# A change to a kernel

A Trainium2 kernel in Tile. Each change is traced through the code before it is run; then its result is given, and at the end why.

## The inputs

From the reference program:

~~~python
kernel_name = 'mk_seq_postln_d1_jaxref_r8_7bf0c0'
~~~

The reference program's inputs, by name, type and shape:

~~~text
L0_attn_x: float32 [4, 1024, 128]
L0_attn_Wq: float32 [128, 128]
L0_attn_bq: float32 [128]
L0_attn_Wk: float32 [128, 128]
L0_attn_bk: float32 [128]
L0_attn_Wv: float32 [128, 128]
L0_attn_bv: float32 [128]
L0_attn_Wa: float32 [16, 128]
L0_attn_ba: float32 [16]
L0_attn_Wb: float32 [16, 128]
L0_attn_bb: float32 [16]
L0_attn_conv_q: float32 [128, 1, 4]
L0_attn_conv_k: float32 [128, 1, 4]
L0_attn_conv_v: float32 [128, 1, 4]
L0_attn_Wo: float32 [128, 128]
L0_attn_bo: float32 [128]
L0_ffn_in_proj_w: float32 [384, 128]
L0_ffn_in_proj_b: float32 [384]
L0_ffn_out_w: float32 [128, 128]
L0_ffn_out_b: float32 [128]
L0_ffn_gate_w: float32 [8, 128]
L0_ffn_gate_b: float32 [8]
L0_ffn_w1: float32 [8, 512, 128]
L0_ffn_b1: float32 [8, 512]
L0_ffn_w2: float32 [8, 128, 512]
L0_ffn_b2: float32 [8, 128]
L0_ffn_ln1_g: float32 [128]
L0_ffn_ln1_b: float32 [128]
L0_ffn_ln2_g: float32 [128]
L0_ffn_ln2_b: float32 [128]
~~~

## The kernel

This version passes the check below. Lines that stand in the diff are not repeated here, as marked.

~~~python
from contextlib import ExitStack
import concourse.bass as bass
import concourse.tile as tile
from concourse import mybir
from concourse._compat import with_exitstack
from concourse.masks import make_identity
F32 = mybir.dt.float32
AF = mybir.ActivationFunctionType
ALU = mybir.AluOpType
AX = mybir.AxisListType
ADD, SUB, MUL = ALU.add, ALU.subtract, ALU.mult
P = 128
B, N, C = 4, 1024, 128
H, DH = 16, 8
HD = DH // 2
# ... lines 16 to 29 stand in the diff
    const = ctx.enter_context(tc.tile_pool(name="const", bufs=1))
    pa = ctx.enter_context(tc.tile_pool(name="pa", bufs=1))
    pr = ctx.enter_context(tc.tile_pool(name="pr", bufs=1))
    pl = ctx.enter_context(tc.tile_pool(name="pl", bufs=1))
    psum = ctx.enter_context(
        tc.tile_pool(name="psum", bufs=2, space=bass.MemoryType.PSUM)
    )
    dram = ctx.enter_context(
# ... lines 38 to 44 stand in the diff
    make_identity(nc, ident)
    wqkv = ct([P, 3, C], "wqkv")
    nc.sync.dma_start(wqkv, d["wqkvT"])
    bqkv = ct([P, 3], "bqkv")
    nc.sync.dma_start(bqkv, d["bqkv"])
    cw = ct([P, 3, KC], "cw")
    nc.sync.dma_start(cw, d["cw"])
    wab0 = ct([P, 2, H], "wab0")
    nc.sync.dma_start(wab0, d["wabT"])
    bab = ct([P, 2], "bab")
    nc.sync.dma_start(bab, d["bab"])
    diag = ct([P, 3, KC, P], "diag")
    for i in range(3):
        for j in range(KC):
            nc.vector.tensor_scalar(
                diag[:, i, j, :], ident, cw[:, i, j : j + 1], None, MUL
            )
# ... lines 62 to 80 stand in the diff
    rows = {}
    for name in ("bo", "out_b", "ln1_g", "ln1_b", "ln2_g", "ln2_b"):
# ... lines 83 to 96 stand in the diff
        for name, t in rows.items():
# ... lines 98 to 123 stand in the diff
        xT = pa.tile([P, B, T], F32, tag="xT", name=f"xT{c}")
        nc.scalar.copy(xT, ps)
        z = pa.tile([P, 3, B, T + 3], F32, tag="z", name=f"z{c}", bufs=2)
        zs[c] = z
        for i in range(3):
            ps = psum.tile([P, B, T], F32, tag="pa", name=f"ps_z{c}_{i}")
            nc.tensor.matmul(ps, lhsT=wqkv[:, i, :], rhs=xT, start=True, stop=True)
            nc.scalar.activation(
                z[:, i, :, 2 : T + 2], ps, AF.Silu, bias=bqkv[:, i : i + 1]
            )
        zf = z.rearrange("p i b t -> p (i b) t")
        if c == 0:
            nc.gpsimd.memset(zf[:, :, 0:2], 0.0)
        else:
            before_z = zs[c - 1].rearrange("p i b t -> p (i b) t")
            nc.gpsimd.tensor_copy(zf[:, :, 0:2], before_z[:, :, T : T + 2])
            nc.gpsimd.tensor_copy(before_z[:, :, T + 2 : T + 3], zf[:, :, 2:3])
        if c == NCHUNK - 1:
            nc.gpsimd.memset(zf[:, :, T + 2 : T + 3], 0.0)
        ps = psum.tile([P, 2, T], F32, tag="pa", name=f"ps_g{c}")
        for b in range(B):
            for i in range(2):
                nc.tensor.matmul(
                    ps[32 * b : 32 * b + 32, i, :],
                    lhsT=wab[:, i, :, :],
                    rhs=xT[:, b, :],
# ... lines 150 to 166 stand in the diff
                nc.tensor.matmul(
                    ps,
                    lhsT=diag[:, i, j, :],
                    rhs=z[:, i, :, j : j + T],
# ... lines 171 to 357 stand in the diff
        return pl.tile(shape, F32, tag=name.rstrip("0123456789"), name=name, bufs=bufs)
    def layernorm(r, y):
        st = small([P, B, 6], "ln_st", 2)
        mv = small([P, B, 2], "ln_mv", 2)
        for s in range(B):
            nc.vector.bn_stats(st[:, s, :], r[:, s, :])
            nc.vector.bn_aggr(mv[:, s, :], st[:, s, :])
        rs = small([P, B], "ln_rs", 2)
        nc.gpsimd.tensor_tensor(rs, mv[:, :, 1], eps_ln, ADD)
        nc.gpsimd.tensor_tensor(rs, rs, neg_half, ALU.pow)
        nm = small([P, B], "ln_nm", 2)
        nc.vector.scalar_tensor_tensor(nm, mv[:, :, 0], -1.0, rs, MUL, MUL)
        for s in range(B):
            nc.scalar.activation(
                y[:, s, :],
                r[:, s, :],
                AF.Identity,
                bias=nm[:, s : s + 1],
                scale=rs[:, s : s + 1],
            )
# ... lines 378 to 407 stand in the diff
        transposed(x1, x1T, c, "x1T")
# ... lines 409 to 420 stand in the diff
                qkv[:, None, :, C : 2 * C].to_broadcast([P, 2, B, C]),
                MUL,
            )
            nc.vector.tensor_reduce(
                sc[:, s : s + 2],
                prod.rearrange("p s t (h e) -> p s t h e", e=DH),
                AX.X,
                ADD,
            )
        mx = small([P, B, H], f"mx{c}")
        nc.vector.tensor_reduce(
            mx, sc.rearrange("p s t h -> p s h t"), AX.X, ALU.max
        )
        nc.vector.tensor_tensor(
            sc, sc, mx[:, :, None, :].to_broadcast([P, B, B, H]), SUB
        )
        nc.scalar.activation(sc, sc, AF.Exp, scale=float(DH) ** -0.5)
        den = small([P, B, H], f"den{c}")
        nc.vector.tensor_reduce(den, sc.rearrange("p s t h -> p s h t"), AX.X, ADD)
        nc.vector.reciprocal(den, den)
        nc.vector.tensor_tensor(
            sc, sc, den[:, :, None, :].to_broadcast([P, B, B, H]), MUL
# ... lines 443 to 449 stand in the diff
                    sc[:, s + i, :, :, None].to_broadcast([P, B, H, DH]),
                    qkv[:, :, 2 * C : 3 * C].rearrange("p t (h e) -> p t h e", e=DH),
                    MUL,
                )
            gp.tensor_tensor(prod[:, :, 0:2], prod[:, :, 0:2], prod[:, :, 2:4], ADD)
            gp.tensor_tensor(cx[:, s : s + 2], prod[:, :, 0], prod[:, :, 1], ADD)
        cxT = tile2k(f"cxT{c}")
        transposed(cx, cxT, c, "cxT")
        x1b = tile2k(f"x1b{c}")
        gp.tensor_tensor(x1b, x1, row(rows["out_b"]), ADD)
        ps = psum.tile([P, B, C], F32, tag="pc", name=f"ps_ao{c}")
        for s in range(B):
            nc.tensor.matmul(
                ps[:, s, :], lhsT=cxT[:, s, :], rhs=out_w, start=True, stop=True
            )
        r2 = tile2k(f"r2_{c}")
        nc.vector.tensor_tensor(r2, ps, x1b, ADD)
        x2 = tile2k(f"x2_{c}", "x2", 2)
        layernorm(r2, x2)
        gp.tensor_tensor(x2, x2, row(rows["ln1_g"]), MUL)
# ... lines 470 to 476 stand in the diff
            )
        pb = small([P, B, E], f"pb{c}")
        nc.vector.tensor_tensor(
            pb, ps, gate_b[:, None, :].to_broadcast([P, B, E]), ADD
        )
        g4 = small([P, B], f"gm{c}")
        nc.vector.tensor_reduce(g4, pb, AX.X, ALU.max)
        nc.vector.tensor_tensor(pb, pb, g4[:, :, None].to_broadcast([P, B, E]), SUB)
        nc.scalar.activation(pb, pb, AF.Exp)
        g5 = small([P, B], f"gs{c}")
        nc.vector.tensor_reduce(g5, pb, AX.X, ADD)
        nc.vector.reciprocal(g5, g5)
        nc.vector.tensor_tensor(pb, pb, g5[:, :, None].to_broadcast([P, B, E]), MUL)
        gt_ = small([P, B, E, E], f"gt{c}")
        eq = small([P, B, E, E], f"eq{c}")
        other = pb[:, :, None, :].to_broadcast([P, B, E, E])
        own = pb[:, :, :, None].to_broadcast([P, B, E, E])
        nc.vector.tensor_tensor(gt_, other, own, ALU.is_gt)
        nc.vector.tensor_tensor(eq, other, own, ALU.is_equal)
        nc.vector.tensor_tensor(
            eq, eq, before[:, None, :, :].to_broadcast([P, B, E, E]), MUL
        )
        nc.vector.tensor_tensor(gt_, gt_, eq, ADD)
        cb = small([P, B, E], f"cb{c}", 2)
        nc.vector.tensor_reduce(cb, gt_, AX.X, ADD)
        nc.vector.tensor_scalar(cb, cb, 1.5, None, ALU.is_lt)
        nc.vector.tensor_tensor(cb, cb, pb, MUL)
        g6 = small([P, B], f"gd{c}")
        nc.vector.tensor_reduce(g6, cb, AX.X, ADD)
        nc.vector.reciprocal(g6, g6)
        nc.vector.tensor_tensor(cb, cb, g6[:, :, None].to_broadcast([P, B, E]), MUL)
        routed[c] = (x1, x2, x2T, cb)
# ... lines 509 to 522 stand in the diff
            )
# ... lines 524 to 540 stand in the diff
                    AF.Relu,
                    bias=b1[:, e, f : f + 1],
                )
                hs.append(h)
            ps = psum.tile([P, B, C], F32, tag="pc", name=f"ps_m{c}_{e}")
            for s in range(B):
                for f in range(NF):
# ... lines 548 to 554 stand in the diff
            m = tile2k(f"m{c}_{e}", "m", 2)
            nc.vector.tensor_tensor(
                m, ps, cb[:, :, e : e + 1].to_broadcast([P, B, C]), MUL
            )
            gp.tensor_tensor(acc, acc, m, ADD)
        y = tile2k(f"y{c}")
        layernorm(acc, y)
        gp.tensor_tensor(y, y, row(rows["ln2_g"]), MUL)
        gp.tensor_tensor(y, y, row(rows["ln2_b"]), ADD)
        gp.tensor_tensor(y, y, x1, ADD)
        res = tile2k(f"res{c}")
        layernorm(y, res)
        nc.sync.dma_start(
            out[:, c * T : (c + 1) * T, :].rearrange("b t c -> t b c"), res
        )
    project(0)
    project(1)
    prepare(0)
    load_layer_weights()
    for c in range(NCHUNK):
        if c + 2 < NCHUNK:
            project(c + 2)
        if c + 1 < NCHUNK:
            prepare(c + 1)
        if c > 0:
            attend(c - 1)
# ... lines 581 to 586 stand in the diff
def _arrays(i):
    import numpy as np
    i = {n.removeprefix("L0_"): np.asarray(v) for n, v in i.items()}
    def at(n):
        return i["attn_" + n]
    def ff(n):
        return i["ffn_" + n]
    def heads(v):
        return np.tile(np.repeat(v, 2), B)
    a = {
        "x": at("x"),
        "wqkvT": np.stack([at(n).T for n in ("Wq", "Wk", "Wv")], 1),
        "bqkv": np.stack([at(n) for n in ("bq", "bk", "bv")], 1),
# ... lines 600 to 608 stand in the diff
        "b1T": ff("b1").reshape(E, NF, P).transpose(2, 0, 1),
        "w2T": ff("w2").transpose(2, 0, 1).reshape(NF, P, E, C).transpose(1, 2, 0, 3),
        "b2": ff("b2"),
        "bo": at("bo"),
    }
    for n in ("out_b", "gate_b", "ln1_g", "ln1_b", "ln2_g", "ln2_b"):
        a[n] = ff(n)
    return {n: np.ascontiguousarray(v) for n, v in a.items()}
def kernel(**inputs):
    import concourse.bacc as bacc
    from concourse.bass_utils import run_bass_kernel_spmd
    nc = bacc.Bacc("TRN2", target_bir_lowering=False, num_devices=1)
    arrays, aps = {}, {}
    for n, v in _arrays(inputs).items():
        arrays[f"in_{n}"] = v
        aps[n] = nc.dram_tensor(
            f"in_{n}", v.shape, mybir.dt.from_np(v.dtype), kind="ExternalInput"
        ).ap()
    out = nc.dram_tensor("out", (B, N, C), F32, kind="ExternalOutput").ap()
    with tile.TileContext(nc) as tc:
        delta_moe_kernel(tc, aps, out)
    r = run_bass_kernel_spmd(nc, [arrays], core_ids=[0])
    return r.results[0]["out"]
~~~

## The check

Each version is built for the chip and then run in the instruction-level simulator with its race detector on. The run must end, and the outputs must be finite and agree with the reference within bounds. A version can fail by a data race, a semaphore race, a deadlock, NaN or inf, wrong values, a read of memory that it has not written, or a refusal by the build. The simulator fills memory that was never written with NaN and refuses most reads of bytes that still belong to an earlier tile. Tile gives a tile its slot at its first write; tiles of one tag take their slots in the order in which the code first writes them, while other ready work may be reordered; a deadlock over slots is found when the kernel is built.

## Change 1, to the kernel above

~~~diff
--- before.py
+++ after.py
@@ -16,14 +16,19 @@
 KC = 4
 T = 128
 NCHUNK = N // T
-J = 4
+J = 8
 NB = T // J
+BN = B * NB
 PAIRS = J * (J - 1) // 2
+ROWS = PAIRS + J
 SUBB = 4
+HALF = NB // 2
 E, F = 8, 512
 NF = F // P
 def pair(j, i):
     return j * (j - 1) // 2 + i
+def row_of(j):
+    return j * (j + 1) // 2
 @with_exitstack
 def delta_moe_kernel(ctx: ExitStack, tc: tile.TileContext, d: dict, out: bass.AP):
     nc = tc.nc
@@ -38,7 +43,7 @@
         tc.tile_pool(name="bounce", bufs=2, space=bass.MemoryType.DRAM)
     )
     def work(name):
-        return pr.tile([P, DH * T], F32, tag="work", name=name, bufs=4)
+        return pr.tile([P, 1536], F32, tag="work", name=name, bufs=3)
     def ct(shape, name):
         return const.tile(shape, F32, tag=name, name=name)
     ident = ct([P, P], "ident")
@@ -62,19 +67,17 @@
     wab = ct([P, 2, H, 2], "wab")
     for f in range(2):
         nc.vector.tensor_copy(wab[:, :, :, f], wab0)
-    ones = ct([P, P], "ones")
+    ones = ct([P, 32], "ones")
     nc.vector.memset(ones, 1.0)
     eps_ln = ct([P, 4], "eps_ln")
     nc.vector.memset(eps_ln, 1e-5)
     neg_half = ct([P, 4], "neg_half")
     nc.vector.memset(neg_half, -0.5)
-    w1 = ct([P, E, F], "w1")
-    w2 = ct([P, E, NF, C], "w2")
     b1 = ct([P, E, NF], "b1")
     b2 = ct([E, C], "b2")
-    wo = ct([P, DH, 2, C], "wo")
+    wo = ct([P, C], "wo")
     in_w = ct([P, 3 * C], "in_w")
-    in_b = ct([1, 3 * C], "in_b")
+    in_b = ct([P, 3 * C], "in_b")
     out_w = ct([P, C], "out_w")
     gate_w = ct([P, E], "gate_w")
     gate_b = ct([P, E], "gate_b")
@@ -83,14 +86,9 @@
         rows[name] = ct([P, C], name)
     before = ct([P, E, E], "before")
     def load_layer_weights():
-        nc.gpsimd.memset(wo, 0.0)
-        for b in range(B):
-            for f in range(2):
-                nc.sync.dma_start(
-                    wo[32 * b + f : 32 * b + 32 : 2, :, b % 2, :], d["woT"]
-                )
+        nc.sync.dma_start(wo, d["woT"])
         nc.sync.dma_start(in_w, d["in_wT"])
-        nc.sync.dma_start(in_b, d["in_b"])
+        nc.sync.dma_start(in_b, d["in_b"].partition_broadcast(P))
         nc.sync.dma_start(out_w, d["out_wT"])
         nc.sync.dma_start(gate_w, d["gate_wT"])
         nc.sync.dma_start(gate_b, d["gate_b"].partition_broadcast(P))
@@ -98,26 +96,55 @@
             nc.sync.dma_start(t, d[name].partition_broadcast(P))
         nc.sync.dma_start(b1, d["b1T"])
         nc.sync.dma_start(b2, d["b2"])
-        for e in range(E):
-            nc.sync.dma_start(w1[:, e, :], d["w1T"][:, e, :])
-            nc.sync.dma_start(w2[:, e, :, :], d["w2T"][:, e, :, :])
         nc.gpsimd.memset(before, 0.0)
         for e in range(1, E):
             nc.gpsimd.memset(before[:, e, 0:e], 1.0)
-    tinv = []
+    head_sum = ct([P, H, 2], "head_sum")
+    nc.gpsimd.memset(head_sum, 1.0)
+    nc.gpsimd.affine_select(
+        out=head_sum,
+        in_=head_sum,
+        compare_op=ALU.is_ge,
+        fill=0.0,
+        base=0,
+        pattern=[[-DH, H], [0, 2]],
+        channel_multiplier=1,
+    )
+    nc.gpsimd.affine_select(
+        out=head_sum,
+        in_=head_sum,
+        compare_op=ALU.is_ge,
+        fill=0.0,
+        base=DH - 1,
+        pattern=[[DH, H], [0, 2]],
+        channel_multiplier=-1,
+    )
+    spread = ct([P, B, H, DH], "spread")
+    nc.gpsimd.memset(spread, 0.0)
+    nc.gpsimd.affine_select(
+        out=spread,
+        in_=spread,
+        compare_op=ALU.not_equal,
+        fill=1.0,
+        base=0,
+        pattern=[[-32, B], [-2, H], [0, DH]],
+        channel_multiplier=1,
+    )
+    def spread_heads(ps, b, t):
+        nc.tensor.matmul(ps, lhsT=spread[:, b], rhs=t, start=True, stop=True)
+    decay = []
     for n in range(2):
-        t = ct([P, NB, J, J], f"tinv{n}")
+        t = ct([P, NB, J, J + 1], f"decay{n}")
         nc.gpsimd.memset(t, 0.0)
         for j in range(J):
-            nc.gpsimd.memset(t[:, :, j, j], 1.0)
-        tinv.append(t)
-    xts, zs, gates = {}, {}, {}
+            nc.gpsimd.memset(t[:, :, j, j + 1], 1.0)
+        decay.append(t)
+    zs, gates = {}, {}
     def project(c):
-        xt = pa.tile([P, B, C], F32, tag="xt", name=f"xt{c}", bufs=4)
+        xt = pa.tile([P, B, C], F32, tag="xt", name=f"xt{c}", bufs=2)
         nc.sync.dma_start(
             xt, d["x"][:, c * T : (c + 1) * T, :].rearrange("b t c -> t b c")
         )
-        xts[c] = xt
         ps = psum.tile([P, B, T], F32, tag="pa", name=f"ps_xT{c}")
         for b in range(B):
             nc.tensor.transpose(ps[:, b, :], xt[:, b, :], ident)
@@ -150,17 +177,23 @@
                     start=True,
                     stop=True,
                 )
-        g = pr.tile([P, 2, T], F32, tag="gates", name=f"gates{c}", bufs=3)
+        g = pr.tile([P, 2, T], F32, tag="gates", name=f"gates{c}", bufs=2)
         for i in range(2):
             nc.scalar.activation(
                 g[:, i, :], ps[:, i, :], AF.Sigmoid, bias=bab[:, i : i + 1]
             )
         gates[c] = g
     pre = {}
+    def over(t, m):
+        return t[:, None, :].to_broadcast([P, m, t.shape[-1]])
     def prepare(c):
+        gp = nc.gpsimd
         z = zs.pop(c)
-        bounce = dram.tile([3, B, P, T], F32, tag="bounce", name=f"bounce{c}")
-        rn = pr.tile([P, 2, T], F32, tag="rn", name=f"rn{c}")
+        bounce = dram.tile([5, B, P, T], F32, tag="bounce", name=f"bounce{c}", bufs=3)
+        def leave(i, t):
+            nc.sync.dma_start(bounce[i].rearrange("b c t -> c b t"), t)
+        rn = pr.tile([P, 2, T], F32, tag="rn", name=f"rn{c}", bufs=2)
+        ys = []
         for i in range(3):
             ps = psum.tile([P, B, T], F32, tag="pa", name=f"ps_c{c}_{i}")
             for j in range(KC):
@@ -171,187 +204,255 @@
                     start=(j == 0),
                     stop=(j == KC - 1),
                 )
-            y = pa.tile([P, B, T], F32, tag="conv", name=f"conv{c}_{i}", bufs=2)
+            y = pa.tile([P, B, T], F32, tag="conv", name=f"conv{c}_{i}", bufs=4)
+            ys.append(y)
             nc.scalar.activation(y, ps, AF.Silu)
-            nc.sync.dma_start(bounce[i].rearrange("b c t -> c b t"), y)
             if i < 2:
-                sq = pa.tile([P, B, T], F32, tag="conv", name=f"sq{c}_{i}", bufs=2)
+                sq = pa.tile([P, B, T], F32, tag="conv", name=f"sq{c}_{i}", bufs=4)
                 nc.scalar.activation(sq, y, AF.Square)
                 ps = psum.tile([P, T], F32, tag="pa", name=f"ps_n{c}_{i}")
                 for b in range(B):
                     nc.tensor.matmul(
                         ps[32 * b : 32 * b + 32, :],
-                        lhsT=ones[:, 0:32],
+                        lhsT=ones,
                         rhs=sq[:, b, :],
                         start=True,
                         stop=True,
                     )
                 nc.scalar.activation(rn[:, i, :], ps, AF.Sqrt)
-        q = pr.tile([P, HD, T], F32, tag="q", name=f"q{c}", bufs=2)
-        k = pr.tile([P, DH, T], F32, tag="k", name=f"k{c}", bufs=2)
-        v = pr.tile([P, HD, T], F32, tag="v", name=f"v{c}", bufs=2)
+        leave(0, ys[0])
+        nc.vector.tensor_scalar(rn, rn, 1e-6, None, ADD)
+        nc.vector.reciprocal(rn, rn)
+        a, bb = gates[c][:, 0, :], gates.pop(c)[:, 1, :]
+        av = a.rearrange("p (n j) -> p n j", j=J)
+        dt = decay[c % 2]
+        gp.tensor_copy(dt[:, :, 0, 0], av[:, :, 0])
+        for j in range(1, J):
+            gp.tensor_tensor(
+                dt[:, :, j, 0 : j + 1],
+                dt[:, :, j - 1, 0 : j + 1],
+                av[:, :, j : j + 1].to_broadcast([P, NB, j + 1]),
+                MUL,
+            )
+        nb = pr.tile([P, NB, J], F32, tag="nb", name=f"nb{c}")
+        gp.tensor_scalar(nb, bb.rearrange("p (n j) -> p n j", j=J), -1.0, None, MUL)
+        nbg = pr.tile([P, NB, J], F32, tag="nbg", name=f"nbg{c}")
+        gp.tensor_tensor(nbg, nb, dt[:, :, :, 0], MUL)
+        coef = pr.tile([P, NB, PAIRS], F32, tag="coef", name=f"coef{c}")
+        for j in range(1, J):
+            gp.tensor_tensor(
+                coef[:, :, pair(j, 0) : pair(j, j)],
+                dt[:, :, j, 1 : j + 1],
+                nb[:, :, j : j + 1].to_broadcast([P, NB, j]),
+                MUL,
+            )
+        def spread_by(out, t, y, name):
+            ps = psum.tile([P, B, T], F32, tag="pa", name=f"ps_{name}{c}")
+            for b in range(B):
+                spread_heads(ps[:, b, :], b, t)
+            nc.vector.tensor_tensor(out, ps, y, MUL)
+        def flat(t):
+            return t.rearrange("p n j -> p (n j)")
+        k = pa.tile([P, B, T], F32, tag="k", name=f"k{c}")
+        spread_by(k, rn[:, 1, :], ys[1], "rk")
+        leave(1, k)
+        x = pa.tile([P, 2, B, T], F32, tag="x", name=f"x{c}")
+        spread_by(x[:, 0], flat(nbg), k, "nbg")
+        spread_by(x[:, 1], bb, ys[2], "b")
+        kd = pa.tile([P, B, T], F32, tag="kd", name=f"kd{c}")
+        spread_by(kd, dt[:, :, J - 1, 1 : J + 1], k, "last")
+        leave(2, kd)
+        kv = k.rearrange("p b (n j) -> p (b n) j", j=J)
+        ps = psum.tile([P, NB * PAIRS], F32, tag="pa", name=f"ps_kk{c}")
+        for g in range(2):
+            kk = work(f"kk{c}_{g}")[:, 0 : BN // 2 * PAIRS]
+            kk = kk.rearrange("p (n q) -> p n q", q=PAIRS)
+            cut = slice(g * BN // 2, (g + 1) * BN // 2)
+            for j in range(1, J):
+                gp.tensor_tensor(
+                    kk[:, :, pair(j, 0) : pair(j, j)],
+                    kv[:, cut, 0:j],
+                    kv[:, cut, j : j + 1].to_broadcast([P, BN // 2, j]),
+                    MUL,
+                )
+            for m in range(2):
+                b = 2 * g + m
+                nc.tensor.matmul(
+                    ps[32 * b : 32 * b + 32, :],
+                    lhsT=head_sum,
+                    rhs=kk[:, m * NB : (m + 1) * NB, :],
+                    start=True,
+                    stop=True,
+                )
+        nl = coef.rearrange("p n q -> p (n q)")
+        nc.vector.tensor_tensor(nl, ps, nl, MUL)
+        nlc = pa.tile([P, B, NB * PAIRS], F32, tag="nlc", name=f"nlc{c}")
+        for b in range(B):
+            ps = psum.tile([P, NB * PAIRS], F32, tag="pa", name=f"ps_nl{c}_{b}")
+            spread_heads(ps, b, nl)
+            nc.scalar.copy(nlc[:, b, :], ps)
+        nlv = nlc.rearrange("p b (n q) -> p (b n) q", q=PAIRS)
+        xv = x.rearrange("p x b (n j) -> p x (b n) j", j=J)
+        for j in range(1, J):
+            t = work(f"row{c}_{j}")[:, 0 : 2 * BN * (j + 1)]
+            t = t.rearrange("p (x n i) -> p x n i", x=2, i=j + 1)
+            nc.scalar.copy(t[:, :, :, j], xv[:, :, :, j])
+            gp.tensor_tensor(
+                t[:, :, :, 0:j],
+                xv[:, :, :, 0:j],
+                nlv[:, None, :, pair(j, 0) : pair(j, j)].to_broadcast([P, 2, BN, j]),
+                MUL,
+            )
+            nc.vector.tensor_reduce(xv[:, :, :, j], t, AX.X, ADD)
+        leave(3, x[:, 0])
+        leave(4, x[:, 1])
+        def rows_of(i, n):
+            return bounce[i].rearrange("b (h e) t -> (b h) e t", e=n)
+        ks = pr.tile([P, DH, T], F32, tag="kd_r", name=f"kd_r{c}", bufs=2)
+        for f in range(2):
+            nc.sync.dma_start(ks[f::2], rows_of(2, DH))
+        w = work(f"w{c}")[:, 0 : DH * T].rearrange("p (e t) -> p e t", e=DH)
+        for f in range(2):
+            nc.sync.dma_start(w[f::2], rows_of(3, DH))
+        u0 = pr.tile([P, HD, T], F32, tag="u0", name=f"u0_{c}", bufs=2)
+        nc.sync.dma_start(u0, rows_of(4, HD))
+        wt = pr.tile([P, T, DH], F32, tag="wt", name=f"wt{c}", bufs=2)
+        nc.scalar.copy(wt.rearrange("p t e -> p e t"), w)
+        pre[c] = (dt, rn, bounce, ks, u0, wt)
+    def ring(name):
+        return psum.tile([P, HALF, HD * DH + HD * J], F32, tag="su", name=name)
+    current = [None]
+    found = {}
+    def recur(c):
+        dt, rn, bounce, ks, u0, wt = pre.pop(c)
+        if c == 0:
+            current[0] = ring("su_first")
+            nc.vector.memset(current[0][:, 0, 0 : HD * DH], 0.0)
+        st = pr.tile([P, NB, DH, HD], F32, tag="st", name=f"st{c}")
+        ut = pr.tile([P, T, HD], F32, tag="ut", name=f"ut{c}")
+        for n in range(NB):
+            if n % SUBB == 0:
+                z1 = pr.tile(
+                    [P, SUBB, HD, J, DH + 1], F32, tag="z1", name=f"z1_{c}_{n}", bufs=2
+                )
+                for m in range(SUBB):
+                    nc.scalar.copy(
+                        z1[:, m, :, :, DH], u0[:, :, (n + m) * J : (n + m + 1) * J]
+                    )
+            su = current[0]
+            here = su[:, n % HALF, :]
+            s = here[:, 0 : HD * DH].rearrange("p (d e) -> p d e", e=DH)
+            u = here[:, HD * DH :].rearrange("p (d j) -> p d j", j=J)
+            cut = slice(n * J, (n + 1) * J)
+            z1n = z1[:, n % SUBB]
+            nc.vector.tensor_tensor(
+                z1n[:, :, :, 0:DH],
+                s[:, :, None, :].to_broadcast([P, HD, J, DH]),
+                wt[:, None, cut, :].to_broadcast([P, HD, J, DH]),
+                MUL,
+            )
+            nc.vector.tensor_reduce(u, z1n, AX.X, ADD)
+            final = c == NCHUNK - 1 and n == NB - 1
+            if not final:
+                p3 = pr.tile(
+                    [P, HD, DH, J + 1], F32, tag="p3", name=f"p3_{c}_{n}", bufs=2
+                )
+                nc.vector.tensor_scalar(
+                    p3[:, :, :, J], s, dt[:, n, J - 1, 0:1], None, MUL
+                )
+                nc.vector.tensor_tensor(
+                    p3[:, :, :, 0:J],
+                    u[:, :, None, :].to_broadcast([P, HD, DH, J]),
+                    ks[:, None, :, cut].to_broadcast([P, HD, DH, J]),
+                    MUL,
+                )
+                if n % HALF == HALF - 1:
+                    current[0] = ring(f"su{c}_{n}")
+                nc.vector.tensor_reduce(
+                    current[0][:, (n + 1) % HALF, 0 : HD * DH].rearrange(
+                        "p (d e) -> p d e", e=DH
+                    ),
+                    p3,
+                    AX.X,
+                    ADD,
+                )
+            if n % HALF == HALF - 1:
+                m = n + 1 - HALF
+                nc.scalar.copy(
+                    st[:, m : m + HALF].rearrange("p n e d -> p n d e"),
+                    su[:, :, 0 : HD * DH].rearrange("p n (d e) -> p n d e", e=DH),
+                )
+                nc.scalar.copy(
+                    ut[:, m * J : (m + HALF) * J, :].rearrange(
+                        "p (n j) d -> p n d j", j=J
+                    ),
+                    su[:, :, HD * DH :].rearrange("p n (d j) -> p n d j", j=J),
+                )
+        found[c] = (dt, rn, bounce, st, ut)
+    outs = {}
+    def output(c):
+        gp = nc.gpsimd
+        dt, rn, bounce, st, ut = found.pop(c)
+        q = pr.tile([P, HD, T], F32, tag="q", name=f"q{c}")
         nc.sync.dma_start(q, bounce[0].rearrange("b (h e) t -> (b h) e t", e=HD))
+        k = pr.tile([P, DH, T], F32, tag="k_r", name=f"k_r{c}")
         for f in range(2):
             nc.sync.dma_start(
                 k[f::2], bounce[1].rearrange("b (h e) t -> (b h) e t", e=DH)
             )
-        nc.sync.dma_start(v, bounce[2].rearrange("b (h e) t -> (b h) e t", e=HD))
-        nc.vector.tensor_scalar(rn, rn, 1e-6, None, ADD)
-        nc.vector.reciprocal(rn, rn)
-        def over(t, m):
-            return t[:, None, :].to_broadcast([P, m, T])
-        gp = nc.gpsimd
-        gp.tensor_tensor(k, k, over(rn[:, 1, :], DH), MUL)
-        gp.tensor_tensor(q, q, over(rn[:, 0, :], HD), MUL)
-        a, bb = gates[c][:, 0, :], gates[c][:, 1, :]
-        def by_step(t):
-            return t.rearrange("p (n j) -> p j n", j=J)
-        av = by_step(a)
-        dp = pr.tile([P, PAIRS, NB], F32, tag="dp", name=f"dp{c}")
-        gt = pr.tile([P, T], F32, tag="gt", name=f"gt{c}", bufs=2)
-        gv = by_step(gt)
-        gp.tensor_copy(gv[:, 0, :], av[:, 0, :])
-        for j in range(1, J):
-            if j > 1:
-                gp.tensor_tensor(
-                    dp[:, pair(j, 0) : pair(j, j - 1), :],
-                    dp[:, pair(j - 1, 0) : pair(j - 1, j - 1), :],
-                    av[:, j : j + 1, :].to_broadcast([P, j - 1, NB]),
-                    MUL,
-                )
-            gp.tensor_copy(dp[:, pair(j, j - 1), :], av[:, j, :])
-            gp.tensor_tensor(gv[:, j, :], gv[:, j - 1, :], av[:, j, :], MUL)
-        nb = pr.tile([P, T], F32, tag="nb", name=f"nb{c}")
-        gp.tensor_scalar(nb, bb, -1.0, None, MUL)
-        nbv = by_step(nb)
-        nbg = pr.tile([P, T], F32, tag="nbg", name=f"nbg{c}")
-        gp.tensor_tensor(nbg, nb, gt, MUL)
-        dl = pr.tile([P, T], F32, tag="dl", name=f"dl{c}")
-        dlv = by_step(dl)
-        gp.tensor_copy(dlv[:, 0 : J - 1, :], dp[:, pair(J - 1, 0) : PAIRS, :])
-        gp.memset(dlv[:, J - 1, :], 1.0)
-        kg = pr.tile([P, DH, T], F32, tag="kg", name=f"kg{c}", bufs=2)
-        gp.tensor_tensor(kg, k, over(nbg, DH), MUL)
-        kd = pr.tile([P, DH, T], F32, tag="kd", name=f"kd{c}", bufs=2)
-        gp.tensor_tensor(kd, k, over(dl, DH), MUL)
-        kv = k.rearrange("p e (n j) -> p j n e", j=J)
-        nl = pr.tile([P, PAIRS, NB], F32, tag="nl", name=f"nl{c}")
-        for j in range(1, J):
-            kk = work(f"kk{c}_{j}")[:, 0 : (J - 1) * NB * DH]
-            kk = kk.rearrange("p (j n e) -> p j n e", j=J - 1, e=DH)
+        qt = pr.tile([P, T, HD], F32, tag="qt", name=f"qt{c}")
+        gp.tensor_tensor(
+            qt.rearrange("p t d -> p d t"), q, over(rn[:, 0, :], HD), MUL
+        )
+        qg = pr.tile([P, NB, J, HD], F32, tag="qg", name=f"qg{c}")
+        qtv = qt.rearrange("p (n j) d -> p n j d", j=J)
+        gp.tensor_tensor(
+            qg, qtv, dt[:, :, :, 0:1].to_broadcast([P, NB, J, HD]), MUL
+        )
+        utv = ut.rearrange("p (n j) d -> p n j d", j=J)
+        qu = pr.tile([P, NB, ROWS], F32, tag="qu", name=f"qu{c}")
+        for j in range(J):
+            t = work(f"qu{c}_{j}")[:, 0 : NB * (j + 1) * HD]
+            t = t.rearrange("p (n i d) -> p n i d", n=NB, d=HD)
             gp.tensor_tensor(
-                kk[:, 0:j],
-                kv[:, 0:j],
-                kv[:, j : j + 1].to_broadcast([P, j, NB, DH]),
+                t,
+                utv[:, :, 0 : j + 1, :],
+                qtv[:, :, j : j + 1, :].to_broadcast([P, NB, j + 1, HD]),
                 MUL,
             )
-            nc.vector.tensor_reduce(
-                nl[:, pair(j, 0) : pair(j, j), :], kk[:, 0:j], AX.X, ADD
-            )
-        gp.tensor_tensor(nl, nl, dp, MUL)
-        for j in range(1, J):
-            row = nl[:, pair(j, 0) : pair(j, j), :]
+            mine = qu[:, :, row_of(j) : row_of(j + 1)]
+            nc.vector.tensor_reduce(mine, t, AX.X, ADD)
+            gp.tensor_tensor(mine, mine, dt[:, :, j, 1 : j + 2], MUL)
+        o = pr.tile([P, DH, T], F32, tag="o", name=f"o{c}")
+        ov = o.rearrange("p e (n j) -> p n e j", j=J)
+        kv = k.rearrange("p e (n j) -> p n e j", j=J)
+        for j in range(J):
+            w = HD + j + 1
+            t = work(f"o{c}_{j}")[:, 0 : NB * DH * w]
+            t = t.rearrange("p (n e w) -> p n e w", n=NB, w=w)
             gp.tensor_tensor(
-                row, row, nbv[:, j : j + 1, :].to_broadcast([P, j, NB]), MUL
-            )
-        ti = tinv[c % 2]
-        tv = ti.rearrange("p n j i -> p j i n")
-        for j in range(1, J):
-            gp.tensor_copy(tv[:, j, 0:j, :], nl[:, pair(j, 0) : pair(j, j), :])
-            for m in range(1, j):
-                tmp = pr.tile([P, J, NB], F32, tag="subst", name=f"subst{c}_{j}_{m}")
-                gp.tensor_tensor(
-                    tmp[:, 0:m, :],
-                    tv[:, m, 0:m, :],
-                    nl[:, pair(j, m), None, :].to_broadcast([P, m, NB]),
-                    MUL,
-                )
-                gp.tensor_tensor(
-                    tv[:, j, 0:m, :], tv[:, j, 0:m, :], tmp[:, 0:m, :], ADD
-                )
-        pre[c] = (q, k, v, a, bb, gt, kg, kd, ti)
-    state = [None]
-    outs = {}
-    def recur(c):
-        q, k, v, a, bb, gt, kg, kd, ti = pre.pop(c)
-        if c == 0:
-            s = pr.tile([P, HD, DH], F32, tag="s_first", name="s_first", bufs=2)
-            nc.vector.memset(s, 0.0)
-            state[0] = s
-        start = state[0]
-        u = pr.tile([P, HD, T], F32, tag="u", name=f"u{c}", bufs=2)
-        for n in range(NB):
-            if n % SUBB == 0:
-                p1 = pr.tile(
-                    [P, SUBB, HD, J, DH + 1], F32, tag="p1", name=f"p1_{c}_{n}", bufs=2
-                )
-                cut = slice(n * J, (n + SUBB) * J)
-                nc.vector.tensor_tensor(
-                    p1[:, :, :, :, DH],
-                    v[:, :, cut].rearrange("p d (n j) -> p n d j", j=J),
-                    bb[:, cut]
-                    .rearrange("p (n j) -> p n j", j=J)[:, :, None, :]
-                    .to_broadcast([P, SUBB, HD, J]),
-                    MUL,
-                )
-            s = state[0]
-            cut = slice(n * J, (n + 1) * J)
-            p1n = p1[:, n % SUBB]
-            nc.vector.tensor_tensor(
-                p1n[:, :, :, 0:DH],
-                s[:, :, None, :].to_broadcast([P, HD, J, DH]),
-                kg[:, :, cut]
-                .rearrange("p e j -> p j e")[:, None, :, :]
-                .to_broadcast([P, HD, J, DH]),
+                t[:, :, :, 0:HD],
+                st,
+                qg[:, :, j : j + 1, :].to_broadcast([P, NB, DH, HD]),
                 MUL,
             )
-            w = pr.tile([P, HD, J], F32, tag="w", name=f"w{c}_{n}", bufs=3)
-            nc.vector.tensor_reduce(w, p1n, AX.X, ADD)
-            p3 = pr.tile([P, HD, DH, J + 1], F32, tag="p3", name=f"p3_{c}_{n}", bufs=3)
-            nc.vector.tensor_scalar(
-                p3[:, :, :, J], s, gt[:, (n + 1) * J - 1 : (n + 1) * J], None, MUL
-            )
-            p2 = pr.tile([P, HD, J, J], F32, tag="p2", name=f"p2_{c}_{n}", bufs=3)
-            nc.vector.tensor_tensor(
-                p2,
-                ti[:, n, None, :, :].to_broadcast([P, HD, J, J]),
-                w[:, :, None, :].to_broadcast([P, HD, J, J]),
+            gp.tensor_tensor(
+                t[:, :, :, HD:w],
+                kv[:, :, :, 0 : j + 1],
+                qu[:, :, None, row_of(j) : row_of(j + 1)].to_broadcast(
+                    [P, NB, DH, j + 1]
+                ),
                 MUL,
             )
-            nc.vector.tensor_reduce(u[:, :, cut], p2, AX.X, ADD)
-            nc.vector.tensor_tensor(
-                p3[:, :, :, 0:J],
-                u[:, :, None, cut].to_broadcast([P, HD, DH, J]),
-                kd[:, None, :, cut].to_broadcast([P, HD, DH, J]),
-                MUL,
-            )
-            last = n == NB - 1
-            s2 = pr.tile(
-                [P, HD, DH],
-                F32,
-                tag="s_first" if last else "s",
-                name=f"s{c}_{n}",
-                bufs=2 if last else 3,
-            )
-            nc.vector.tensor_reduce(s2, p3, AX.X, ADD)
-            state[0] = s2
-        o = pr.tile([P, DH, T], F32, tag="o", name=f"o{c}")
-        for r in range(HD):
-            st = work(f"st{c}_{r}").rearrange("p (e t) -> p e t", e=DH)
-            nc.gpsimd.tensor_tensor(
-                st, u[:, r : r + 1, :].to_broadcast([P, DH, T]), k, MUL
-            )
-            for e in range(DH):
-                nc.vector.tensor_tensor_scan(
-                    st[:, e, :], a, st[:, e, :], start[:, r, e : e + 1], MUL, ADD
-                )
-            qr = q[:, r : r + 1, :].to_broadcast([P, DH, T])
-            if r == 0:
-                nc.gpsimd.tensor_tensor(o, st, qr, MUL)
-            else:
-                nc.gpsimd.tensor_tensor(st, st, qr, MUL)
-                nc.gpsimd.tensor_tensor(o, o, st, ADD)
-        outs[c] = o
+            nc.vector.tensor_reduce(ov[:, :, :, j], t, AX.X, ADD)
+        back = dram.tile([2, B, P, T], F32, tag="back", name=f"back{c}")
+        oc = pr.tile([P, 2, B, T], F32, tag="oc", name=f"oc{c}")
+        for f in range(2):
+            nc.sync.dma_start(
+                back[f].rearrange("b (h e) t -> (b h) e t", e=DH), o[f::2]
+            )
+            nc.sync.dma_start(oc[:, f], back[f].rearrange("b c t -> c b t"))
+        outs[c] = oc
     def tile2k(name, tag="tmp", bufs=4):
         return pl.tile([P, B, C], F32, tag=tag, name=name, bufs=bufs)
     def small(shape, name, bufs=1):
@@ -378,30 +479,32 @@
     def row(t):
         return t[:, None, :].to_broadcast([P, B, C])
     def transposed(t, y, c, name):
-        ps = psum.tile([P, B, P], F32, tag="pt", name=f"ps_{name}{c}")
+        ps = psum.tile([P, B, P], F32, tag="pa", name=f"ps_{name}{c}")
         for s in range(B):
             nc.tensor.transpose(ps[:, s, :], t[:, s, :], ident)
         nc.scalar.copy(y, ps)
     routed = {}
     def attend(c):
         gp = nc.gpsimd
-        o = outs.pop(c)
-        xt = xts.pop(c)
+        oc = outs.pop(c)
+        xt = pa.tile([P, B, C], F32, tag="xt", name=f"xt_again{c}", bufs=2)
+        nc.sync.dma_start(
+            xt, d["x"][:, c * T : (c + 1) * T, :].rearrange("b t c -> t b c")
+        )
         xb = tile2k(f"xb{c}")
         gp.tensor_tensor(xb, xt, row(rows["bo"]), ADD)
         r1 = tile2k(f"r1_{c}")
-        for g in range(2):
-            ps = psum.tile([P, 2, C], F32, tag="pc", name=f"ps_y{c}_{g}")
-            for e in range(DH):
+        ps = psum.tile([P, B, C], F32, tag="pc", name=f"ps_y{c}")
+        for b in range(B):
+            for f in range(2):
                 nc.tensor.matmul(
-                    ps,
-                    lhsT=o[64 * g : 64 * g + 64, e, :],
-                    rhs=wo[64 * g : 64 * g + 64, e, :, :],
-                    start=(e == 0),
-                    stop=(e == DH - 1),
-                )
-            sl = slice(2 * g, 2 * g + 2)
-            nc.vector.tensor_tensor(r1[:, sl, :], ps, xb[:, sl, :], ADD)
+                    ps[:, b, :],
+                    lhsT=oc[:, f, b, :],
+                    rhs=wo,
+                    start=(f == 0),
+                    stop=(f == 1),
+                )
+        nc.vector.tensor_tensor(r1, ps, xb, ADD)
         x1 = tile2k(f"x1_{c}", "x1", 2)
         layernorm(r1, x1)
         x1T = tile2k(f"x1T{c}")
@@ -409,12 +512,11 @@
         qkv = pl.tile([P, B, 3 * C], F32, tag="qkv", name=f"qkv{c}")
         for s in range(B):
             ps = psum.tile([P, 3 * C], F32, tag="pc", name=f"ps_qkv{c}_{s}")
-            nc.tensor.matmul(ps, lhsT=x1T[:, s, :], rhs=in_w, start=True, stop=False)
-            nc.tensor.matmul(ps, lhsT=ones[0:1, :], rhs=in_b, start=False, stop=True)
-            nc.scalar.copy(qkv[:, s, :], ps)
+            nc.tensor.matmul(ps, lhsT=x1T[:, s, :], rhs=in_w, start=True, stop=True)
+            nc.vector.tensor_tensor(qkv[:, s, :], ps, in_b, ADD)
         sc = small([P, B, B, H], f"sc{c}")
         for s in range(0, B, 2):
-            prod = work(f"prod{c}_{s}").rearrange("p (s t c) -> p s t c", s=2, c=C)
+            prod = work(f"prod{c}_{s}")[:, 0 : 2 * B * C].rearrange("p (s t c) -> p s t c", s=2, c=C)
             gp.tensor_tensor(
                 prod,
                 qkv[:, s : s + 2, None, 0:C].to_broadcast([P, 2, B, C]),
@@ -443,7 +545,7 @@
         )
         cx = tile2k(f"cx{c}")
         for s in range(0, B, 2):
-            prod = work(f"ctxp{c}_{s}").rearrange("p (s t c) -> p s t c", s=2, c=C)
+            prod = work(f"ctxp{c}_{s}")[:, 0 : 2 * B * C].rearrange("p (s t c) -> p s t c", s=2, c=C)
             for i in range(2):
                 gp.tensor_tensor(
                     prod[:, i].rearrange("p t (h e) -> p t h e", e=DH),
@@ -470,7 +572,7 @@
         gp.tensor_tensor(x2, x2, row(rows["ln1_b"]), ADD)
         x2T = tile2k(f"x2T{c}", "x2T", 2)
         transposed(x2, x2T, c, "x2T")
-        ps = psum.tile([P, B, E], F32, tag="pt", name=f"ps_gate{c}")
+        ps = psum.tile([P, B, E], F32, tag="pa", name=f"ps_gate{c}")
         for s in range(B):
             nc.tensor.matmul(
                 ps[:, s, :], lhsT=x2T[:, s, :], rhs=gate_w, start=True, stop=True
@@ -509,14 +611,14 @@
     def experts(c):
         gp = nc.gpsimd
         x1, x2, x2T, cb = routed.pop(c)
-        ps = psum.tile([E, B, P], F32, tag="pt", name=f"ps_cbT{c}")
+        ps = psum.tile([E, B, P], F32, tag="pa", name=f"ps_cbT{c}")
         for s in range(B):
             nc.tensor.matmul(
                 ps[:, s, :], lhsT=cb[:, s, :], rhs=ident, start=True, stop=True
             )
         cbT = tile2k(f"cbT{c}")[0:E]
         nc.scalar.copy(cbT, ps)
-        ps = psum.tile([P, B, C], F32, tag="pt", name=f"ps_b2{c}")
+        ps = psum.tile([P, B, C], F32, tag="pa", name=f"ps_b2{c}")
         for s in range(B):
             nc.tensor.matmul(
                 ps[:, s, :], lhsT=cbT[:, s, :], rhs=b2, start=True, stop=True
@@ -524,17 +626,21 @@
         acc = tile2k(f"acc{c}", "acc", 1)
         nc.vector.tensor_tensor(acc, ps, x2, ADD)
         for e in range(E):
+            w1 = pl.tile([P, F], F32, tag="w1", name=f"w1_{c}_{e}", bufs=3)
+            nc.sync.dma_start(w1, d["w1T"][:, e, :])
+            w2 = pl.tile([P, NF, C], F32, tag="w2", name=f"w2_{c}_{e}", bufs=3)
+            nc.sync.dma_start(w2, d["w2T"][:, e, :, :])
             hs = []
             for f in range(NF):
                 ps = psum.tile([P, B * P], F32, tag="ph", name=f"ps_h{c}_{e}_{f}")
                 nc.tensor.matmul(
                     ps,
-                    lhsT=w1[:, e, f * P : (f + 1) * P],
+                    lhsT=w1[:, f * P : (f + 1) * P],
                     rhs=x2T.rearrange("p s t -> p (s t)"),
                     start=True,
                     stop=True,
                 )
-                h = pl.tile([P, B, P], F32, tag="h", name=f"h{c}_{e}_{f}", bufs=6)
+                h = pl.tile([P, B, P], F32, tag="h", name=f"h{c}_{e}_{f}", bufs=5)
                 nc.scalar.activation(
                     h.rearrange("p s t -> p (s t)"),
                     ps,
@@ -548,7 +654,7 @@
                     nc.tensor.matmul(
                         ps[:, s, :],
                         lhsT=hs[f][:, s, :],
-                        rhs=w2[:, e, f, :],
+                        rhs=w2[:, f, :],
                         start=(f == 0),
                         stop=(f == NF - 1),
                     )
@@ -581,6 +687,7 @@
         if c > 1:
             experts(c - 2)
         recur(c)
+        output(c)
     attend(NCHUNK - 1)
     for c in range(NCHUNK - 2, NCHUNK):
         experts(c)
@@ -600,9 +707,9 @@
         "cw": np.stack([at(n)[:, 0, :] for n in ("conv_q", "conv_k", "conv_v")], 1),
         "wabT": np.stack([at("Wa").T, at("Wb").T], 1),
         "bab": np.stack([heads(at("ba")), heads(at("bb"))], 1),
-        "woT": at("Wo").T.reshape(H, DH, C),
+        "woT": at("Wo").T,
         "in_wT": ff("in_proj_w").T,
-        "in_b": ff("in_proj_b")[None],
+        "in_b": ff("in_proj_b"),
         "out_wT": ff("out_w").T,
         "gate_wT": ff("gate_w").T,
         "w1T": ff("w1").transpose(2, 0, 1),
~~~

### Trace

1. Hunks in order.
- Constants: J 4→8, NB=16, BN=64, PAIRS=28, ROWS=36, HALF=8.
- `work`: [P,1536], bufs 3.
- Const pool: `ones` [P,32]; w1/w2 leave; `wo` [P,C]; `in_b` [P,384] broadcast; new `head_sum`, `spread`, `decay0/1` [P,16,8,9].
- `project`: xt bufs 2, gates bufs 2.
- `prepare`: bounce [5,...] bufs 3, rn bufs 2, conv bufs 4; new pa tiles k, x, kd, nlc; PSUM tag "pa" for spread and kk.
- `recur`: state in PSUM tag "su"; z1, p3, st, ut.
- `output`: new; DRAM `back`, tile oc.
- `attend`/`experts`: xt reloaded, tag "pt" merged into "pa", w1/w2 streamed, h bufs 5.
- Driver calls `output(c)`; host shapes of woT and in_b change.

2. PSUM. `ring` is [P,8,32+32] fp32 = 2048 B, one bank. Tags pa, pc, ph, su at 2 slots make 8 banks. `ps_kk` has 448 columns, under 512. In `recur`, `s` is the one PSUM tensor input beside SBUF `wt`, and `u` beside `ks`; the tensor_scalar pointer `dt[...]` is SBUF. GpSimd operands in `output` (st, qg, qu, kv) are SBUF. At n=7 the new ring is first written by the reduce while the old one awaits the scalar copies: two live, two slots. All eight state and u columns of `su` are written before those copies; for the final n=15, `u` is written before the `final` test. At attend, group b finishes (f=0,1) before group b+1 starts, so the bits cleared by the next start belong to a completed sum.

3. SBUF per partition, KiB.
- const: ident .5, wqkv 1.5, diag 6, wab/wab0 .4, in_w 1.5, in_b 1.5, wo .5, out_w .5, b2 .5, rows 3, decay 9, spread 2, small about 1.2: about 28.
- pa: xt 4, xT 2, z 2×6288 B = 12.3, conv 8, k 2, x 4, kd 2, nlc 7: 41.3.
- pr: work 18, gates 2, rn 2, nb/nbg 1, coef 1.75, kd_r 8, u0 4, wt 8, st 2, ut 2, z1 9, p3 2.25, q 2, k_r 4, qt 2, qg 2, qu 2.25, o 4, oc 4: 80.25.
- pl: tmp 8, x1 4, x2 4, x2T 4, acc 2, m 4, h 10, qkv 6, w1 6, w2 6, small about 5: 59.
Total about 208.5 KiB, against about 208 usable per the Trainium skill, "SBUF — State Buffer". Bytes follow.

4. Bytes, each tile rounded to 32.
- const: ident 512, wqkv 1536, bqkv 32, cw 64, wab0 128, bab 32, diag 6144, wab 256, ones 128, eps 32, neg_half 32, b1 128, b2 512, wo 512, in_w 1536, in_b 1536, out_w 512, gate_w 32, gate_b 32, rows 3072, before 256, head_sum 128, spread 2048, decay 9216 = 28416.
- pa: 4096+2048+12608+8192+2048+4096+2048+7168 = 42304.
- pr: 80.25×1024 = 82176.
- pl large: 54×1024 = 55296. Small: ln_st 192, ln_mv 64, ln_rs 64, ln_nm 64, sc 1024, mx 256, den 256, pb 128, gm/gs/gd 96, gt 1024, eq 1024, cb 256 = 4448.
Sum 212640 B against about 212,800 B usable. It fits by about 200 B. With 128 B rounding, about 21 small slots would gain up to 96 B each and the total would overflow by roughly 1 KiB; the padding rule and any further reserve are not in the printed lines. The risk is open but not shown.

5. Slots. `conv`: ys0, sq0, ys1, sq1 take four slots; ys2 needs a release, and sq0 frees after its matmuls. ys1 and ys2 are read by `spread_by` later with no new conv tile pending. `rn` bufs 2: prepare(c+1) runs before output(c), so rn[c] and rn[c+1] are live; rn[c+2] is written after output(c). `gates`: project(c+2) precedes prepare(c+1); gates[c] was consumed by prepare(c) earlier, so two live. `bounce`: two live at once. `decay[c%2]` is rewritten by prepare(c+2), after output(c) in program order. `h`: four live of five. `oc` bufs 1: attend(c−1) precedes output(c). `work`: each tile is consumed before two further ones are needed. No cycle forms.

6. Work sizes. kk 32×28 = 896; row j=7: 2×64×8 = 1024; w 1024; qu 16×8×4 = 512; o j=7: w=12, 16×8×12 = 1536, exactly the tile. Each view is wholly written before its reduce: `t[...,j]` by the scalar copy, `0:j` by GpSimd.

7. Decay table. Column 0 holds the cumulative g; column i+1 the product a_{i+1..j}. Row 0 is [a0,1]. Row 1 columns 0:2 = [a0,1]·a1; column 2 is the constant 1, never overwritten since row j writes 0:j+1 only. `dt[:,:,7,1:9]` gives decay to block end, ending in 1. `coef` row j = −b_j·D_{j,i}.

8. Selectors. Gate partitions are 32b+2h+f. `head_sum` keeps 1 where p−8h ≥ 0 and 7+8h−p ≥ 0: channel p lies in head h. `spread` has value p−32b−2h; `not_equal` keeps 0 and fills 1 where it is zero, so channel (h,e) takes partition 32b+2h. `rn` holds the all-channel norm per batch in every partition of the quadrant, as before. Operands `head_sum` and `spread[:, b]` are multi-dim lhsT with 32 and 128 columns, contiguous.

9. Algebra. Old: u = T⁻¹(s·kg + b·v). New: forward substitution x_j += Σ nl_{j,i} x_i runs on kg (x0) and b·v (x1) in channel layout; linearity gives u = s·w + u0. `rows_of(4, HD)` yields 32 rows per batch, row 2h+f holding v channels 8h+4f.., matching the partitions; `ks[f::2]` and `w[f::2]` duplicate heads, both halves written. The state update is g_last·s + Σ u·kd, as before. Output: o[e,t] = Σ_d q_d S_t[d,e] = Σ_d st[e,d]·q_d·g_j + Σ_{i≤j} k_i[e]·D_{j,i}(q_j·u_i). `dt[:,:,j,1:j+2]` has j+1 entries, matching `row_of(j):row_of(j+1)`. `st` is the block-start state, transposed to (e,d) by the copy. q is normalised in `qt`; bounce[1] holds normalised k.

10. Projection. `o[f::2]` goes to back[f] as (b h) e → channel 8h+e; `oc[:, f, b]` is [c,t], and `wo` = Wo.T sums both f halves, as the old duplicated `wo` did. The strided-partition DMA source steps through dim 0 only. Bounce slices 0–4 are each written by `leave` before their reads, and Tile tracks the pool tiles.

11. Weighing. Indices, slot counts and the recurrence close. The riskiest new access is the PSUM ring hand-over, closed by `current[0] = ring(...)` coming after `su = current[0]` with two slots. The remaining risks are the SBUF total, about 200 B under the limit, and builder acceptance of access patterns such as `spread_by(kd, dt[:, :, J - 1, 1 : J + 1], ...)`. Neither is shown to fail; the forecast is a pass, with a build refusal next.

Verdict before the run: it passes the check (chance of passing: 62 in 100).

### Result

The version passed the check. It also gave the right result on a Trainium2 chip.

## Why change 1 passed

A near version failed with a data race:

~~~text
PsumBankConflict: PSUM bank conflict (core 0): PE WRITE(ps_rk0_292) and the earlier PE WRITE(ps_rk0_292) both use PSUM bank 1, partitions 0-31, and nothing orders them: the earlier instruction is PE instruction #51 and engine PE is only synchronized with PE instructions through #46. PSUM collision: two Tensor Engine matmuls from different row tiles (stationary operands at SBUF partitions 0 and 32, tiling mode 32x128) write the same PSUM bank quadrant (partitions 0-127 and 0-127) without ordering. The PE array runs different row tiles of one tiling mode concurrently; on trn2 this is NRT error 1004 (PSUM_COLLISION) at 4 or more fp32 columns per matmul and silently wrong sums at 1-2 columns.
[cut]
~~~

From that version to this one (the hunks that bear on the fault; 6 others are left out):

~~~diff
--- before.py
+++ after.py
@@ -120,26 +120,17 @@
         channel_multiplier=-1,
     )
-    spread = ct([P, H, DH], "spread")
+    spread = ct([P, B, H, DH], "spread")
     nc.gpsimd.memset(spread, 0.0)
-    for b in range(B):
-        nc.gpsimd.affine_select(
-            out=spread[32 * b : 32 * b + 32],
-            in_=spread[32 * b : 32 * b + 32],
-            compare_op=ALU.not_equal,
-            fill=1.0,
-            base=0,
-            pattern=[[-2, H], [0, DH]],
-            channel_multiplier=1,
-        )
-    def spread_heads(ps, t):
-        for b in range(B):
-            nc.tensor.matmul(
-                ps[:, b, :],
-                lhsT=spread[32 * b : 32 * b + 32],
-                rhs=t[32 * b : 32 * b + 32],
-                start=True,
-                stop=True,
-                tile_position=(32 * b, 0),
-            )
+    nc.gpsimd.affine_select(
+        out=spread,
+        in_=spread,
+        compare_op=ALU.not_equal,
+        fill=1.0,
+        base=0,
+        pattern=[[-32, B], [-2, H], [0, DH]],
+        channel_multiplier=1,
+    )
+    def spread_heads(ps, b, t):
+        nc.tensor.matmul(ps, lhsT=spread[:, b], rhs=t, start=True, stop=True)
     decay = []
     for n in range(2):
@@ -260,5 +249,6 @@
         def spread_by(out, t, y, name):
             ps = psum.tile([P, B, T], F32, tag="pa", name=f"ps_{name}{c}")
-            spread_heads(ps, t)
+            for b in range(B):
+                spread_heads(ps[:, b, :], b, t)
             nc.vector.tensor_tensor(out, ps, y, MUL)
         def flat(t):
~~~

The place most likely to break is `spread_by`, where four matmuls write `ps[:, b, :]` of one tile `[P, B, T]`: 512 fp32, one PSUM bank.

The near version gave each batch a 32-row operand, `lhsT=spread[32 * b : 32 * b + 32]` with `tile_position=(32 * b, 0)`. That made four row tiles writing all 128 partitions of one bank. The message names this pair: two writes of `ps_rk0`, stationary operands at SBUF partitions 0 and 32, tiling mode 32x128, unordered.

The deciding rule comes from the message and from the Trainium skill, "PSUM — Partial Sum Buffer": different row tiles of one tiling mode must not write the same bank quadrant unordered, even on disjoint columns. On trn2 this gives error 1004 or wrong sums.

The passing version closes it with `nc.tensor.matmul(ps, lhsT=spread[:, b], rhs=t, start=True, stop=True)`. Both operands start at partition 0 and span 128 partitions, so there is a single row tile. The batch choice moves into the data: `pattern=[[-32, B], [-2, H], [0, DH]]` puts the 1 only at partition 32b+2h and zeros elsewhere. Each matmul is a complete group on its own 128 columns, so a later `start=True` clears bits only of finished results.

The writes to `ps[32 * b : 32 * b + 32, :]` are column tiles in separate quadrants, which may share a bank.

The trace in hindsight. Steps 2 to 10 together decided it, but none tested the place where the near version failed. Step 8 checked the values of `spread` and the width of `spread[:, b]`, never whether four matmuls into one bank come from different row tiles; step 11 ranked the PSUM ring as riskiest instead. The byte sums recount to 28416, 42304, 82176, 55296 and 4448, total 212640. Step 4 rested on a guessed padding of 32 B. The result settles both open doubts: SBUF fits, and the strided operand `dt[:, :, J - 1, 1 : J + 1]` builds.

To carry over. When a change adds several matmuls that write one PSUM tile, check the start partition and height of each `lhsT`/`rhs`: operands at different 32-partition row tiles of one tiling mode must not write the same bank quadrant unordered, while full 128-partition operands with a zero-masked selector avoid the collision.
